# A change to a kernel

A Trainium2 kernel in raw Bass. Each change is traced through the code before it is run; then its result is given, and at the end why.

## The inputs

From the reference program:

~~~python
kernel_name = 'mk_lm_tower_d1_tok_ids1024_r4_e821d6'
~~~

The reference program's inputs, by name, type and shape:

~~~text
x: int32 [8, 512]
L0_tok_codebook: float32 [2048, 256]
L0_tok_W1: float32 [256, 1024]
L0_tok_b1: float32 [1024]
L0_tok_W2: float32 [1024, 256]
L0_tok_b2: float32 [256]
L0_attn_Wq: float32 [128, 1024]
L0_attn_Wk: float32 [128, 256]
L0_attn_Wv: float32 [128, 256]
L0_attn_Wo: float32 [1024, 256]
L0_attn_q_phase_angle: float32 [16]
L0_attn_alibi_log_slopes: float32 [16]
L0_ffn_U1: float32 [256, 64]
L0_ffn_V1: float32 [64, 1024]
L0_ffn_b1: float32 [1024]
L0_ffn_U2: float32 [1024, 64]
L0_ffn_V2: float32 [64, 256]
L0_ffn_b2: float32 [256]
~~~

## The kernel

This version passes the check below. Parts that the changes do not touch are left out, as marked.

~~~python
import concourse.bass as bass
from concourse import mybir
from contextlib import ExitStack
F32 = mybir.dt.float32
F32R = mybir.dt.float32r
I32 = mybir.dt.int32
U32 = mybir.dt.uint32
ALU = mybir.AluOpType
ACT = mybir.ActivationFunctionType
P = 128
ROWS, DIM, HID = 2048, 256, 1024
B, T = 8, 512
NT = T // P
HEADS, D, KVH = 16, 64, 4
REP = HEADS // KVH
PAIRS = HEADS // 2
RANK, FF = 64, 1024
KD = DIM // P
KH = HID // P
KF = FF // P
EPS = 1e-5
TRI = T * (NT + 1) // 2
MASKED = 1e30
LEAST_SLOPE = 1e-10
Q_AT = {3: 0, 0: 512, 2: 640, 1: 1024}
K_AT = {0: 0, 1: 512, 3: 896, 2: 1024}
Q_ORDER = (3, 2, 0, 1)
UNITS = ((3,), (2, 0), (1,))
UNIT_AT = {3: 0, 2: 0, 0: 384, 1: 0}
UNIT_OF = {3: 0, 2: 1, 0: 1, 1: 2}
UNIT_DONE = (1, 3, 4)
class Count:
    def __init__(self, sem, per, first=0):
        self.sem, self.per, self.first = sem, per, first
    def at(self, i, k):
        return i * self.per + (k + self.first)
def bank_waits(uses, released):
    order = {name: k + 1 for k, name in enumerate(released)}
    last = {bank: order[name] - len(released) for name, bank in uses}
    out = {}
    for name, bank in uses:
        out[name] = last[bank]
        last[bank] = order[name]
    return out
def lm_tower(nc, x, codebook, W1, b1, W2, b2, Wq, Wk, Wv, Wo, angle, log_slope, U1, V1, c1, U2, V2, c2, out):
    table = nc.dram_tensor("token_table", (ROWS, DIM), F32, kind="Internal").ap()
    with ExitStack() as ctx:
        def sem(name):
            return ctx.enter_context(nc.semaphore(name))
        def sb(name, shape, dt=F32):
            return ctx.enter_context(nc.sbuf_tensor(name, shape, dt))
        ident = sb("ident", [P, P])
        causal = sb("causal", [P, TRI])
        slope = sb("slope", [P, HEADS])
        wq_hi, wq_lo = sb("wq_hi", [P, HEADS * D], F32R), sb("wq_lo", [P, HEADS * D], F32R)
        wk_hi, wk_lo = sb("wk_hi", [P, KVH, 2, D], F32R), sb("wk_lo", [P, KVH, 2, D], F32R)
        wv_hi, wv_lo = sb("wv_hi", [P, KVH * D], F32R), sb("wv_lo", [P, KVH * D], F32R)
        wo_hi, wo_lo = sb("wo_hi", [P, PAIRS, DIM], F32R), sb("wo_lo", [P, PAIRS, DIM], F32R)
        u1_hi, u1_lo = sb("u1_hi", [P, KD, 2, RANK], F32R), sb("u1_lo", [P, KD, 2, RANK], F32R)
        v1_hi, v1_lo = sb("v1_hi", [P, FF], F32R), sb("v1_lo", [P, FF], F32R)
        u2_both = sb("u2_both", [P, KF, 2 * RANK], F32R)
        v2_hi, v2_lo = sb("v2_hi", [P, DIM], F32R), sb("v2_lo", [P, DIM], F32R)
        c1_col = sb("c1_col", [P, KF])
        c2_row = sb("c2_row", [P, DIM])
        ps = ctx.enter_context(nc.psum_tensor("ps", [P, 8 * 512], F32))
        def bank(n):
            return ps[:, n * 512:(n + 1) * 512]
# ... lines 68 to 71 left out
def token_table(nc, part, env):
    g = env
    bank, ident, causal = g["bank"], g["ident"], g["causal"]
    def a_bank(n):
        return bank(3 + n)
    def v_bank(n):
        return bank(6 + n)
    def sem(name):
        return part.enter_context(nc.semaphore(name))
    def sb(name, shape, dt=F32):
        return part.enter_context(nc.sbuf_tensor(name, shape, dt))
    CH = 512
    NC = ROWS // CH
    w1_f, w2_f = sb("w1_f", [P, KD, HID]), sb("w2_f", [P, KH, DIM])
    w1_hi, w1_lo = sb("w1_hi", [P, KD, HID], F32R), sb("w1_lo", [P, KD, HID], F32R)
    w2_hi, w2_lo = sb("w2_hi", [P, KH, DIM], F32R), sb("w2_lo", [P, KH, DIM], F32R)
    b1_col, b2_row = sb("b1_col", [P, KH]), sb("b2_row", [P, DIM])
    wq_f, rot, rot2 = sb("wq_f", [P, HEADS * D]), sb("rot", [P, HEADS * D]), sb("rot2", [P, HEADS * D])
    wk_f, wv_f, wo_f = sb("wk_f", [P, KVH * D]), sb("wv_f", [P, KVH * D]), sb("wo_f", [P, PAIRS, DIM])
    u1_f, v1_f, u2_f, v2_f = (sb("u1_f", [P, KD, RANK]), sb("v1_f", [P, FF]), sb("u2_f", [P, KF, RANK]),
                              sb("v2_f", [P, DIM]))
    ang, turns_i, turns = sb("ang", [P, HEADS]), sb("turns_i", [P, HEADS], I32), sb("turns", [P, HEADS])
    sin_t, half, cos_t, inv = sb("sin_t", [P, HEADS]), sb("half", [P, HEADS]), sb("cos_t", [P, HEADS]), sb("inv", [P, HEADS])
    ls = sb("ls", [P, HEADS])
    key_i = sb("key_i", [P, T], I32)
    rows = sb("rows", [P, NT, DIM])
    ct_hi, ct_lo = sb("ct_hi", [P, KD, CH], F32R), sb("ct_lo", [P, KD, CH], F32R)
    hid = sb("hid", [P, 2, CH])
    hid_hi, hid_lo = sb("hid_hi", [P, KH, CH], F32R), sb("hid_lo", [P, KH, CH], F32R)
    made = sb("made", [P, NT, DIM])
    w1_in, w2_in, b_in, rows_in, ang_in, rest_in = (sem("w1_in"), sem("w2_in"), sem("b_in"), sem("rows_in"),
                                                    sem("ang_in"), sem("rest_in"))
    w1_hi_done, w2_hi_done, w_done = sem("w1_hi_done"), sem("w2_hi_done"), sem("w_done")
    ident_done, pool_step, v_step, trig_in, trig_out = (sem("ident_done"), sem("pool_step"), sem("v_step"),
                                                        sem("trig_in"), sem("trig_out"))
    stored = sem("stored")
    v_uses = [("ct0", 0), ("ct1", 1), ("row0", 0), ("row1", 1)]
    v_wait = bank_waits(v_uses, [n for n, _ in v_uses])
    a_wait = bank_waits([(m, m % 3) for m in range(KH)], range(KH))
    ct_full, ct_hi_done, v_free = Count(sem("ct_full"), 2), Count(sem("ct_hi_done"), 2), Count(sem("v_free"), 4, 2)
    hid_full, hid_made, hid_split = Count(sem("hid_full"), KH), Count(sem("hid_made"), KH, 3), Count(sem("hid_split"), KH, 2)
    hid_hi_done = Count(sem("hid_hi_done"), KH)
    row_full, stores = Count(sem("row_full"), 2), Count(stored, 16, 16)
    rows_free, rows_got = Count(sem("rows_free"), 1, 1), Count(rows_in, 16)
    def twice(t, n):
        return t.rearrange("p (n d) -> p n d", n=n).unsqueeze(2).broadcast_to([P, n, 2, D])
    with nc.Block() as block:
        @block.sync
        def _(sp):
            sp.sem_inc(stored, 16)
            sp.dma_start(w1_f[:, :, :], g["W1"].rearrange("(k p) n -> p k n", p=P)).then_inc(w1_in, 16)
            sp.dma_start(b1_col[:, :], g["b1"].rearrange("(k p) -> p k", p=P), allow_slow_non_contiguous=True).then_inc(b_in, 16)
            sp.dma_start(b2_row[:, :], g["b2"].partition_broadcast(P)).then_inc(b_in, 16)
            sp.dma_start(w2_f[:, :, :], g["W2"].rearrange("(k p) n -> p k n", p=P)).then_inc(w2_in, 16)
            for i in range(NC):
                sp.wait_ge(rows_free.sem, rows_free.at(i, 0))
                sp.dma_start(rows[:, :, :], g["codebook"][bass.ds(i * CH, CH), :].rearrange("(t p) n -> p t n", p=P))\
                    .then_inc(rows_in, 16)
                sp.wait_ge(v_free.sem, v_free.at(i, 4))
                sp.dma_start(g["table"][bass.ds(i * CH, CH), :].rearrange("(t p) n -> p t n", p=P), made[:, :, :])\
                    .then_inc(stored, 16)
            sp.wait_ge(stored, 16 * NC + 16)
        @block.gpsimd
        def _(pool):
            pool.dma_start(ang[:, :], g["angle"].partition_broadcast(P)).then_inc(ang_in, 16)
            pool.dma_start(ls[:, :], g["log_slope"].partition_broadcast(P)).then_inc(ang_in, 16)
            pool.dma_start(wq_f[:, :], g["Wq"]).then_inc(ang_in, 16)
            pool.dma_start(wk_f[:, :], g["Wk"]).then_inc(rest_in, 16)
            pool.dma_start(wv_f[:, :], g["Wv"]).then_inc(rest_in, 16)
            pool.dma_start(wo_f[:, :, :], g["Wo"].rearrange("(k p) n -> p k n", p=P)).then_inc(rest_in, 16)
            pool.dma_start(u1_f[:, :, :], g["U1"].rearrange("(k p) n -> p k n", p=P)).then_inc(rest_in, 16)
            pool.dma_start(v1_f[0:RANK, :], g["V1"]).then_inc(rest_in, 16)
            pool.dma_start(v1_f[RANK:P, :], g["V1"]).then_inc(rest_in, 16)
            pool.dma_start(u2_f[:, :, :], g["U2"].rearrange("(k p) n -> p k n", p=P)).then_inc(rest_in, 16)
            pool.dma_start(v2_f[0:RANK, :], g["V2"]).then_inc(rest_in, 16)
            pool.dma_start(v2_f[RANK:P, :], g["V2"]).then_inc(rest_in, 16)
            pool.dma_start(g["c1_col"][:, :], g["c1"].rearrange("(k p) -> p k", p=P), allow_slow_non_contiguous=True).then_inc(rest_in, 16)
            pool.dma_start(g["c2_row"][:, :], g["c2"].partition_broadcast(P)).then_inc(rest_in, 16)
            steps = [0]
            def step(ins):
                steps[0] += 1
                ins.then_inc(pool_step, 1)
                pool.wait_ge(pool_step, steps[0])
# ... lines 155 to 157 left out
            step(pool.iota(key_i[:, :], pattern=[[1, T]], base=0, channel_multiplier=0))
# ... lines 159 to 164 left out
            pool.wait_ge(rest_in, 16 * 11)
            flat = lambda t: t[:, :, :].rearrange("p a b -> p (a b)")
            for hi, lo, full in ((g["wk_hi"][:, :, :, :], g["wk_lo"][:, :, :, :], twice(wk_f[:, :], KVH)), (g["wv_hi"][:, :], g["wv_lo"][:, :], wv_f[:, :]),
                                 (flat(g["wo_hi"]), flat(g["wo_lo"]), flat(wo_f)), (g["u1_hi"][:, :, :, :], g["u1_lo"][:, :, :, :], twice(flat(u1_f), KD)),
                                 (g["v1_hi"][:, :], g["v1_lo"][:, :], v1_f[:, :]),
                                 (g["u2_both"][:, :, 0:RANK], g["u2_both"][:, :, RANK:2 * RANK], u2_f[:, :, :]),
                                 (g["v2_hi"][:, :], g["v2_lo"][:, :], v2_f[:, :])):
                step(pool.tensor_scalar(hi, full, 1.0, 1.0, ALU.mult, ALU.mult))
                step(pool.tensor_tensor(lo, full, hi.bitcast(F32), ALU.subtract))
        @block.scalar
        def _(act):
            act.sem_inc(hid_made.sem, 3)
            act.wait_ge(w1_in, 16)
            for k in range(KD):
                act.activation(w1_hi[:, k, :], w1_f[:, k, :], ACT.Copy).then_inc(w1_hi_done, 1)
            act.wait_ge(trig_in, 1)
            act.activation(sin_t[:, :], ang[:, :], ACT.Sin).then_inc(trig_out, 1)
            act.activation(half[:, :], ang[:, :], ACT.Sin, scale=0.5).then_inc(trig_out, 1)
            act.activation(g["slope"][:, :], ls[:, :], ACT.Exp).then_inc(trig_out, 1)
            act.wait_ge(w2_in, 16)
            for k in range(2):
                act.activation(w2_hi[:, 4 * k:4 * k + 4, :], w2_f[:, 4 * k:4 * k + 4, :], ACT.Copy).then_inc(w2_hi_done, 1)
            act.wait_ge(b_in, 32)
            for i in range(NC):
                for k in range(KD):
                    act.wait_ge(ct_full.sem, ct_full.at(i, k + 1))
                    act.activation(ct_hi[:, k, :], v_bank(k), ACT.Copy).then_inc(ct_hi_done.sem, 1)
                for m in range(KH):
                    act.wait_ge(hid_split.sem, hid_split.at(i, m - 1))
                    act.wait_ge(hid_full.sem, hid_full.at(i, m + 1))
                    act.activation(hid[:, m % 2, :], a_bank(m % 3), ACT.Gelu_apprx_tanh, bias=b1_col[:, m:m + 1])\
                        .then_inc(hid_made.sem, 1)
        @block.vector
        def _(dve):
            steps = [0]
            def step(ins):
                steps[0] += 1
                ins.then_inc(v_step, 1)
                dve.wait_ge(v_step, steps[0])
            dve.sem_inc(v_free.sem, 2)
            dve.sem_inc(hid_split.sem, 2)
            dve.wait_ge(w1_in, 16)
            for k in range(KD):
                dve.wait_ge(w1_hi_done, k + 1)
                dve.tensor_tensor(w1_lo[:, k, :], w1_f[:, k, :], w1_hi[:, k, :].bitcast(F32), ALU.subtract)\
                    .then_inc(w_done, 1)
            dve.wait_ge(ang_in, 48)
# ... lines 212 to 216 left out
            dve.wait_ge(w2_in, 16)
            for k in range(2):
                dve.wait_ge(w2_hi_done, k + 1)
                dve.tensor_tensor(w2_lo[:, 4 * k:4 * k + 4, :], w2_f[:, 4 * k:4 * k + 4, :],
                                  w2_hi[:, 4 * k:4 * k + 4, :].bitcast(F32), ALU.subtract).then_inc(w_done, 1)
            dve.wait_ge(trig_out, 3)
            step(dve.tensor_tensor(cos_t[:, :], half[:, :], half[:, :], ALU.mult))
            step(dve.tensor_scalar(cos_t[:, :], cos_t[:, :], -2.0, 1.0, ALU.mult, ALU.add))
            step(dve.tensor_scalar(g["slope"][:, :], g["slope"][:, :], LEAST_SLOPE, None, ALU.max))
            step(dve.reciprocal(inv[:, :], g["slope"][:, :]))
            step(dve.tensor_scalar(inv[:, :], inv[:, :], -float(D) ** -0.5, None, ALU.mult))
            step(dve.tensor_tensor(cos_t[:, :], cos_t[:, :], inv[:, :], ALU.mult))
            step(dve.tensor_tensor(sin_t[:, :], sin_t[:, :], inv[:, :], ALU.mult))
            pairs = lambda t, e: t[:, :].rearrange("p (h d e) -> p h d e", h=HEADS, e=2)[:, :, :, e]
            wide = lambda t: t[:, :].unsqueeze(2).broadcast_to([P, HEADS, D // 2])
            step(dve.tensor_tensor(pairs(rot, 0), pairs(wq_f, 0), wide(cos_t), ALU.mult))
            step(dve.tensor_tensor(pairs(rot2, 0), pairs(wq_f, 1), wide(sin_t), ALU.mult))
            step(dve.tensor_tensor(pairs(rot, 1), pairs(wq_f, 0), wide(sin_t), ALU.mult))
            step(dve.tensor_tensor(pairs(rot2, 1), pairs(wq_f, 1), wide(cos_t), ALU.mult))
            step(dve.tensor_tensor(pairs(rot, 0), pairs(rot, 0), pairs(rot2, 0), ALU.subtract))
            step(dve.tensor_tensor(pairs(rot, 1), pairs(rot, 1), pairs(rot2, 1), ALU.add))
            step(dve.tensor_copy(g["wq_hi"][:, :], rot[:, :]))
            step(dve.tensor_tensor(g["wq_lo"][:, :], rot[:, :], g["wq_hi"][:, :].bitcast(F32), ALU.subtract))
            dve.wait_ge(b_in, 32)
            for i in range(NC):
                for k in range(KD):
                    dve.wait_ge(ct_hi_done.sem, ct_hi_done.at(i, k + 1))
                    dve.tensor_tensor(ct_lo[:, k, :], v_bank(k), ct_hi[:, k, :].bitcast(F32), ALU.subtract)\
                        .then_inc(v_free.sem, 1)
                for m in range(KH):
                    dve.wait_ge(hid_made.sem, hid_made.at(i, m + 1))
                    dve.tensor_copy(hid_hi[:, m, :], hid[:, m % 2, :]).then_inc(hid_hi_done.sem, 1)
                    dve.wait_ge(hid_hi_done.sem, hid_hi_done.at(i, m + 1))
                    dve.tensor_tensor(hid_lo[:, m, :], hid[:, m % 2, :], hid_hi[:, m, :].bitcast(F32), ALU.subtract)\
                        .then_inc(hid_split.sem, 1)
                dve.wait_ge(stored, stores.at(i, 0))
                for n in range(2):
                    dve.wait_ge(row_full.sem, row_full.at(i, n + 1))
                    ins = dve.tensor_tensor(made[:, 2 * n:2 * n + 2, :],
                                            v_bank(n).rearrange("p (t n) -> p t n", t=2),
                                            b2_row[:, :].unsqueeze(1).broadcast_to([P, 2, DIM]), ALU.add)
                    ins.then_inc(v_free.sem, 1)
        @block.tensor
        def _(pe):
            pe.sem_inc(rows_free.sem, 1)
            pe.wait_ge(ident_done, 1)
            for i in range(NC):
                pe.wait_ge(rows_in, rows_got.at(i, 16))
                for k in range(KD):
                    pe.wait_ge(v_free.sem, v_free.at(i, v_wait[f"ct{k}"]))
                    for t in range(NT):
                        mm = pe.transpose(v_bank(k)[:, t * P:(t + 1) * P], rows[:, t, k * P:(k + 1) * P], ident[:, :])
                    mm.then_inc(ct_full.sem, 1)
                pe.wait_ge(v_free.sem, v_free.at(i, 2))
                pe.sem_inc(rows_free.sem, 1)
                pe.wait_ge(w_done, 2)
                for m in range(KH):
                    pe.wait_ge(hid_made.sem, hid_made.at(i, a_wait[m]))
                    products = [(w, c) for k in range(KD) for w, c in ((w1_hi[:, k, :], ct_hi[:, k, :]),
                                                                      (w1_lo[:, k, :], ct_hi[:, k, :]),
                                                                      (w1_hi[:, k, :], ct_lo[:, k, :]))]
                    for n, (w, c) in enumerate(products):
                        mm = pe.matmul(a_bank(m % 3), w[:, m * P:(m + 1) * P], c, start=n == 0, stop=n == len(products) - 1)
                    mm.then_inc(hid_full.sem, 1)
                pe.wait_ge(w_done, 4)
                pe.wait_ge(hid_split.sem, hid_split.at(i, KH))
                for n in range(2):
                    pe.wait_ge(v_free.sem, v_free.at(i, v_wait[f"row{n}"]))
                    for t in (2 * n, 2 * n + 1):
                        dst = v_bank(n)[:, (t % 2) * DIM:(t % 2 + 1) * DIM]
                        for m in range(KH):
                            hh, hl = hid_hi[:, m, t * P:(t + 1) * P], hid_lo[:, m, t * P:(t + 1) * P]
                            pe.matmul(dst, hh, w2_hi[:, m, :], start=m == 0, stop=False)
                            pe.matmul(dst, hh, w2_lo[:, m, :], start=False, stop=False)
                            mm = pe.matmul(dst, hl, w2_hi[:, m, :], start=False, stop=m == KH - 1)
                    mm.then_inc(row_full.sem, 1)
ALL = B * HEADS
SLOTS = ALL + HEADS
O_RING = 10
FF_RING = 3
LAG = 2
P_RING = LAG + 1
# ... lines 299 to 332 left out
def layer(nc, part, env):
    g = env
    ident, causal, slope, bank = g["ident"], g["causal"], g["slope"], g["bank"]
    def sem(name):
        return part.enter_context(nc.semaphore(name))
    def sb(name, shape, dt=F32):
        return part.enter_context(nc.sbuf_tensor(name, shape, dt))
    idx = sb("idx", [P, NT], I32)
# ... lines 341 to 360 left out
    o_bank, a_bank, c_bank = bank(5), bank(6), bank(7)
    start, idx_in, rows_in, stored = sem("start"), sem("idx_in"), sem("rows_in"), sem("stored")
# ... lines 363 to 381 left out
    before = {}
    for kinds in ("qkxvf", "wyugd"):
        uses = [use for use in every if use[0] in kinds and (use[0] != "g" or use[2] == 0)]
# ... lines 385 to 394 left out
    with nc.Block() as block:
        @block.sync
        def _(sp):
            for b in range(B):
                sp.wait_ge(d_added, 2 * b + 2)
                sp.dma_start(g["out"][b:b + 1, :, :].rearrange("a (t p) n -> p (a t) n", p=P), h[:, b % 3, :, :])\
                    .then_inc(stored, 16)
            sp.wait_ge(stored, 16 * B)
        @block.gpsimd
        def _(pool):
            def gather(b):
                if b >= 1:
                    pool.wait_ge(rows_in, 16 * NT * b)
                pool.dma_start(idx[:, :], g["x"][b:b + 1, :].rearrange("a (t p) -> p (a t)", p=P),
                               allow_slow_non_contiguous=True).then_inc(idx_in, 16)
                if b >= 3:
                    pool.wait_ge(stored, 16 * (b - 2))
                pool.wait_ge(idx_in, 16 * (b + 1))
                for t in range(NT):
                    pool.indirect_dma_start(out=h[:, b % 3, t, :], out_offset=None, in_=g["table"],
                                            in_offset=bass.IndirectOffsetOnAxis(ap=idx[:, t:t + 1].bitcast(U32), axis=0),
                                            bounds_check=ROWS - 1).then_inc(rows_in, 16)
            def root(name):
                pool.wait_ge(var_done, norm_no[name])
                pool.tensor_tensor(guess[:, :], var[:, :], minus_half[:, :], ALU.pow).then_inc(guess_done, 1)
# ... lines 420 to 526 left out
            def step(ins):
                done[0] += 1
                ins.then_inc(v_step, 1)
            def stepped():
                dve.wait_ge(v_step, done[0])
# ... lines 532 to 675 left out
            def turn_rows(dst, k):
                for t in range(NT):
                    mm = pe.transpose(dst[:, t * P:(t + 1) * P], xn[:, t, k * P:(k + 1) * P], ident[:, :])
                return mm
# ... lines 680 to 789 left out
_INS = ["x", "L0_tok_codebook", "L0_tok_W1", "L0_tok_b1", "L0_tok_W2", "L0_tok_b2", "L0_attn_Wq", "L0_attn_Wk",
        "L0_attn_Wv", "L0_attn_Wo", "L0_attn_q_phase_angle", "L0_attn_alibi_log_slopes", "L0_ffn_U1", "L0_ffn_V1",
        "L0_ffn_b1", "L0_ffn_U2", "L0_ffn_V2", "L0_ffn_b2"]
_OUT = ((B, T, DIM), "float32")
def kernel(**inputs):
# ... lines 795 to 800 left out
    for name in _INS:
        a = _np.ascontiguousarray(inputs[name])
        arrays[f"in_{name}_dram"] = a
        args.append(nc.dram_tensor(f"in_{name}_dram", a.shape, _mybir.dt.from_np(a.dtype), kind="ExternalInput").ap())
    shape, dtype = _OUT
    args.append(nc.dram_tensor("out_dram", shape, _mybir.dt.from_np(_np.dtype(dtype)), kind="ExternalOutput").ap())
# ... lines 807 to 810 left out
~~~

## The check

Each version is built for the chip and then run in the instruction-level simulator with its race detector on. The run must end, and the outputs must be finite and agree with the reference within bounds. A version can fail by a data race, a semaphore race, a deadlock, NaN or inf, wrong values, a read of memory that it has not written, or a refusal by the build. The simulator fills memory that was never written with NaN and refuses most reads of bytes that still belong to an earlier tile. The race detector takes semaphore waits and drains, with what follows from them, as order. Queue order serves between TensorE's matmuls and transposes, except in the row-tile case below; on another engine it does not order a compute instruction's write after an earlier compute instruction's read, whatever the distance. It also counts as data races, when nothing orders them, two engines on one PSUM bank and 32-partition quadrant, reads included; two matmuls from different row tiles of one tiling mode into one bank and quadrant; and two Pool instructions in which different Q7 cores both read or both write the same 16 partitions, the cores being counted from each operand's start partition. A wait on an engine's compute instruction covers its earlier compute instructions. Most reads of SBUF or PSUM bytes last written under another tensor's name are refused, padding included.

## Change 1, to the kernel above

~~~diff
--- before.py
+++ after.py
@@ -29,19 +29,6 @@
 UNIT_AT = {3: 0, 2: 0, 0: 384, 1: 0}
 UNIT_OF = {3: 0, 2: 1, 0: 1, 1: 2}
 UNIT_DONE = (1, 3, 4)
-class Count:
-    def __init__(self, sem, per, first=0):
-        self.sem, self.per, self.first = sem, per, first
-    def at(self, i, k):
-        return i * self.per + (k + self.first)
-def bank_waits(uses, released):
-    order = {name: k + 1 for k, name in enumerate(released)}
-    last = {bank: order[name] - len(released) for name, bank in uses}
-    out = {}
-    for name, bank in uses:
-        out[name] = last[bank]
-        last[bank] = order[name]
-    return out
 def lm_tower(nc, x, codebook, W1, b1, W2, b2, Wq, Wk, Wv, Wo, angle, log_slope, U1, V1, c1, U2, V2, c2, out):
     table = nc.dram_tensor("token_table", (ROWS, DIM), F32, kind="Internal").ap()
     with ExitStack() as ctx:
@@ -52,6 +39,7 @@
         ident = sb("ident", [P, P])
         causal = sb("causal", [P, TRI])
         slope = sb("slope", [P, HEADS])
+        idx = sb("idx", [P, B, NT], I32)
         wq_hi, wq_lo = sb("wq_hi", [P, HEADS * D], F32R), sb("wq_lo", [P, HEADS * D], F32R)
         wk_hi, wk_lo = sb("wk_hi", [P, KVH, 2, D], F32R), sb("wk_lo", [P, KVH, 2, D], F32R)
         wv_hi, wv_lo = sb("wv_hi", [P, KVH * D], F32R), sb("wv_lo", [P, KVH * D], F32R)
@@ -71,17 +59,15 @@
             layer(nc, part, locals())
 def token_table(nc, part, env):
     g = env
-    bank, ident, causal = g["bank"], g["ident"], g["causal"]
-    def a_bank(n):
-        return bank(3 + n)
-    def v_bank(n):
-        return bank(6 + n)
+    bank, ident, causal, slope = g["bank"], g["ident"], g["causal"], g["slope"]
     def sem(name):
         return part.enter_context(nc.semaphore(name))
     def sb(name, shape, dt=F32):
         return part.enter_context(nc.sbuf_tensor(name, shape, dt))
     CH = 512
     NC = ROWS // CH
+    STEPS = NC * KH
+    BEHIND, HID_RING = 2, 4
     w1_f, w2_f = sb("w1_f", [P, KD, HID]), sb("w2_f", [P, KH, DIM])
     w1_hi, w1_lo = sb("w1_hi", [P, KD, HID], F32R), sb("w1_lo", [P, KD, HID], F32R)
     w2_hi, w2_lo = sb("w2_hi", [P, KH, DIM], F32R), sb("w2_lo", [P, KH, DIM], F32R)
@@ -94,59 +80,69 @@
     sin_t, half, cos_t, inv = sb("sin_t", [P, HEADS]), sb("half", [P, HEADS]), sb("cos_t", [P, HEADS]), sb("inv", [P, HEADS])
     ls = sb("ls", [P, HEADS])
     key_i = sb("key_i", [P, T], I32)
-    rows = sb("rows", [P, NT, DIM])
-    ct_hi, ct_lo = sb("ct_hi", [P, KD, CH], F32R), sb("ct_lo", [P, KD, CH], F32R)
+    rows = sb("rows", [P, 2, NT, DIM])
+    ct_hi, ct_lo = sb("ct_hi", [P, 2, KD, CH], F32R), sb("ct_lo", [P, 2, KD, CH], F32R)
     hid = sb("hid", [P, 2, CH])
-    hid_hi, hid_lo = sb("hid_hi", [P, KH, CH], F32R), sb("hid_lo", [P, KH, CH], F32R)
+    hid_hi, hid_lo = sb("hid_hi", [P, HID_RING, CH], F32R), sb("hid_lo", [P, HID_RING, CH], F32R)
     made = sb("made", [P, NT, DIM])
-    w1_in, w2_in, b_in, rows_in, ang_in, rest_in = (sem("w1_in"), sem("w2_in"), sem("b_in"), sem("rows_in"),
-                                                    sem("ang_in"), sem("rest_in"))
-    w1_hi_done, w2_hi_done, w_done = sem("w1_hi_done"), sem("w2_hi_done"), sem("w_done")
+    w1_in, w2_in = [sem(f"w1_in{k}") for k in range(KD)], [sem(f"w2_in{k}") for k in range(4)]
+    rows_in, b_in = [sem(f"rows_in{n}") for n in range(2)], sem("b_in")
+    ang_in, wq_in, rest_in, idx_in, stored = sem("ang_in"), sem("wq_in"), sem("rest_in"), sem("idx_in"), sem("stored")
+    w1_high, w1_low, w2_high, w2_low = sem("w1_high"), sem("w1_low"), sem("w2_high"), sem("w2_low")
     ident_done, pool_step, v_step, trig_in, trig_out = (sem("ident_done"), sem("pool_step"), sem("v_step"),
                                                         sem("trig_in"), sem("trig_out"))
-    stored = sem("stored")
-    v_uses = [("ct0", 0), ("ct1", 1), ("row0", 0), ("row1", 1)]
-    v_wait = bank_waits(v_uses, [n for n, _ in v_uses])
-    a_wait = bank_waits([(m, m % 3) for m in range(KH)], range(KH))
-    ct_full, ct_hi_done, v_free = Count(sem("ct_full"), 2), Count(sem("ct_hi_done"), 2), Count(sem("v_free"), 4, 2)
-    hid_full, hid_made, hid_split = Count(sem("hid_full"), KH), Count(sem("hid_made"), KH, 3), Count(sem("hid_split"), KH, 2)
-    hid_hi_done = Count(sem("hid_hi_done"), KH)
-    row_full, stores = Count(sem("row_full"), 2), Count(stored, 16, 16)
-    rows_free, rows_got = Count(sem("rows_free"), 1, 1), Count(rows_in, 16)
+    rest_high = sem("rest_high")
+    ct_full, ct_high, ct_low = sem("ct_full"), sem("ct_high"), sem("ct_low")
+    hid_full, hid_made, hid_high, hid_low, hid_used = (sem("hid_full"), sem("hid_made"), sem("hid_high"), sem("hid_low"),
+                                                       sem("hid_used"))
+    row_half, row_kept = sem("row_half"), sem("row_kept")
+    def hid_bank(n):
+        return bank(n % 2)
+    def ct_bank(k):
+        return bank(2 + k)
+    def row_bank(t):
+        return bank(4 + t)[:, 0:DIM]
     def twice(t, n):
         return t.rearrange("p (n d) -> p n d", n=n).unsqueeze(2).broadcast_to([P, n, 2, D])
+    flat = lambda t: t[:, :, :].rearrange("p a b -> p (a b)")
+    halves = {8: (g["wk_hi"][:, :, :, :], g["wk_lo"][:, :, :, :], twice(wk_f[:, :], KVH)),
+              9: (g["wv_hi"][:, :], g["wv_lo"][:, :], wv_f[:, :]),
+              10: (g["u1_hi"][:, :, :, :], g["u1_lo"][:, :, :, :], twice(flat(u1_f), KD)),
+              11: (g["v1_hi"][:, :], g["v1_lo"][:, :], v1_f[:, :]),
+              12: (g["u2_both"][:, :, 0:RANK], g["u2_both"][:, :, RANK:2 * RANK], u2_f[:, :, :]),
+              13: (g["v2_hi"][:, :], g["v2_lo"][:, :], v2_f[:, :]),
+              14: (g["wo_hi"][:, 0:4, :], g["wo_lo"][:, 0:4, :], wo_f[:, 0:4, :]),
+              15: (g["wo_hi"][:, 4:8, :], g["wo_lo"][:, 4:8, :], wo_f[:, 4:8, :])}
     with nc.Block() as block:
         @block.sync
         def _(sp):
-            sp.sem_inc(stored, 16)
-            sp.dma_start(w1_f[:, :, :], g["W1"].rearrange("(k p) n -> p k n", p=P)).then_inc(w1_in, 16)
-            sp.dma_start(b1_col[:, :], g["b1"].rearrange("(k p) -> p k", p=P), allow_slow_non_contiguous=True).then_inc(b_in, 16)
+            def load_rows(i):
+                if i >= 2:
+                    sp.wait_ge(ct_full, KD * (i - 1))
+                sp.dma_start(rows[:, i % 2, :, :], g["codebook"][i * CH:(i + 1) * CH, :].rearrange("(t p) n -> p t n", p=P))\
+                    .then_inc(rows_in[i % 2], 16)
+            load_rows(0)
+            for k in range(KD):
+                sp.dma_start(w1_f[:, k, :], g["W1"][k * P:(k + 1) * P, :]).then_inc(w1_in[k], 16)
+                if k == 0:
+                    sp.dma_start(b1_col[:, :], g["b1"].rearrange("(k p) -> p k", p=P), allow_slow_non_contiguous=True)\
+                        .then_inc(b_in, 16)
+            for k in range(4):
+                sp.dma_start(w2_f[:, 2 * k:2 * k + 2, :], g["W2"][2 * k * P:(2 * k + 2) * P, :]
+                             .rearrange("(k p) n -> p k n", p=P)).then_inc(w2_in[k], 16)
             sp.dma_start(b2_row[:, :], g["b2"].partition_broadcast(P)).then_inc(b_in, 16)
-            sp.dma_start(w2_f[:, :, :], g["W2"].rearrange("(k p) n -> p k n", p=P)).then_inc(w2_in, 16)
+            for i in range(1, NC):
+                load_rows(i)
             for i in range(NC):
-                sp.wait_ge(rows_free.sem, rows_free.at(i, 0))
-                sp.dma_start(rows[:, :, :], g["codebook"][bass.ds(i * CH, CH), :].rearrange("(t p) n -> p t n", p=P))\
-                    .then_inc(rows_in, 16)
-                sp.wait_ge(v_free.sem, v_free.at(i, 4))
-                sp.dma_start(g["table"][bass.ds(i * CH, CH), :].rearrange("(t p) n -> p t n", p=P), made[:, :, :])\
-                    .then_inc(stored, 16)
-            sp.wait_ge(stored, 16 * NC + 16)
+                for n in range(2):
+                    sp.wait_ge(row_kept, 2 * i + n + 1)
+                    at = i * CH + n * 2 * P
+                    sp.dma_start(g["table"][at:at + 2 * P, :].rearrange("(t p) n -> p t n", p=P),
+                                 made[:, 2 * n:2 * n + 2, :]).then_inc(stored, 16)
+            sp.wait_ge(idx_in, 16)
+            sp.wait_ge(stored, 16 * 2 * NC)
         @block.gpsimd
         def _(pool):
-            pool.dma_start(ang[:, :], g["angle"].partition_broadcast(P)).then_inc(ang_in, 16)
-            pool.dma_start(ls[:, :], g["log_slope"].partition_broadcast(P)).then_inc(ang_in, 16)
-            pool.dma_start(wq_f[:, :], g["Wq"]).then_inc(ang_in, 16)
-            pool.dma_start(wk_f[:, :], g["Wk"]).then_inc(rest_in, 16)
-            pool.dma_start(wv_f[:, :], g["Wv"]).then_inc(rest_in, 16)
-            pool.dma_start(wo_f[:, :, :], g["Wo"].rearrange("(k p) n -> p k n", p=P)).then_inc(rest_in, 16)
-            pool.dma_start(u1_f[:, :, :], g["U1"].rearrange("(k p) n -> p k n", p=P)).then_inc(rest_in, 16)
-            pool.dma_start(v1_f[0:RANK, :], g["V1"]).then_inc(rest_in, 16)
-            pool.dma_start(v1_f[RANK:P, :], g["V1"]).then_inc(rest_in, 16)
-            pool.dma_start(u2_f[:, :, :], g["U2"].rearrange("(k p) n -> p k n", p=P)).then_inc(rest_in, 16)
-            pool.dma_start(v2_f[0:RANK, :], g["V2"]).then_inc(rest_in, 16)
-            pool.dma_start(v2_f[RANK:P, :], g["V2"]).then_inc(rest_in, 16)
-            pool.dma_start(g["c1_col"][:, :], g["c1"].rearrange("(k p) -> p k", p=P), allow_slow_non_contiguous=True).then_inc(rest_in, 16)
-            pool.dma_start(g["c2_row"][:, :], g["c2"].partition_broadcast(P)).then_inc(rest_in, 16)
             steps = [0]
             def step(ins):
                 steps[0] += 1
@@ -155,6 +151,8 @@
             step(pool.memset(ident[:, :], 0.0))
             pool.affine_select(out=ident[:, :], in_=ident[:, :], compare_op=ALU.not_equal, fill=1.0, base=0,
                                pattern=[[-1, P]], channel_multiplier=1).then_inc(ident_done, 1)
+            pool.dma_start(ang[:, :], g["angle"].partition_broadcast(P)).then_inc(ang_in, 16)
+            pool.dma_start(ls[:, :], g["log_slope"].partition_broadcast(P)).then_inc(ang_in, 16)
             step(pool.iota(key_i[:, :], pattern=[[1, T]], base=0, channel_multiplier=0))
             for q in range(NT):
                 n = P * (q + 1)
@@ -162,38 +160,55 @@
                 step(pool.affine_select(out=causal[:, Q_AT[q]:Q_AT[q] + n], in_=causal[:, Q_AT[q]:Q_AT[q] + n],
                                         compare_op=ALU.is_ge, fill=MASKED, base=P * q, pattern=[[-1, n]],
                                         channel_multiplier=1))
-            pool.wait_ge(rest_in, 16 * 11)
-            flat = lambda t: t[:, :, :].rearrange("p a b -> p (a b)")
-            for hi, lo, full in ((g["wk_hi"][:, :, :, :], g["wk_lo"][:, :, :, :], twice(wk_f[:, :], KVH)), (g["wv_hi"][:, :], g["wv_lo"][:, :], wv_f[:, :]),
-                                 (flat(g["wo_hi"]), flat(g["wo_lo"]), flat(wo_f)), (g["u1_hi"][:, :, :, :], g["u1_lo"][:, :, :, :], twice(flat(u1_f), KD)),
-                                 (g["v1_hi"][:, :], g["v1_lo"][:, :], v1_f[:, :]),
-                                 (g["u2_both"][:, :, 0:RANK], g["u2_both"][:, :, RANK:2 * RANK], u2_f[:, :, :]),
-                                 (g["v2_hi"][:, :], g["v2_lo"][:, :], v2_f[:, :])):
-                step(pool.tensor_scalar(hi, full, 1.0, 1.0, ALU.mult, ALU.mult))
-                step(pool.tensor_tensor(lo, full, hi.bitcast(F32), ALU.subtract))
+            pool.wait_ge(w1_in[KD - 1], 16)
+            pool.dma_start(wq_f[:, :], g["Wq"]).then_inc(wq_in, 16)
+            pool.dma_start(wk_f[:, :], g["Wk"]).then_inc(rest_in, 16)
+            pool.dma_start(wv_f[:, :], g["Wv"]).then_inc(rest_in, 16)
+            pool.dma_start(u1_f[:, :, :], g["U1"].rearrange("(k p) n -> p k n", p=P)).then_inc(rest_in, 16)
+            pool.dma_start(v1_f[0:RANK, :], g["V1"]).then_inc(rest_in, 16)
+            pool.dma_start(v1_f[RANK:P, :], g["V1"]).then_inc(rest_in, 16)
+            pool.dma_start(u2_f[:, :, :], g["U2"].rearrange("(k p) n -> p k n", p=P)).then_inc(rest_in, 16)
+            pool.dma_start(v2_f[0:RANK, :], g["V2"]).then_inc(rest_in, 16)
+            pool.dma_start(v2_f[RANK:P, :], g["V2"]).then_inc(rest_in, 16)
+            pool.dma_start(wo_f[:, :, :], g["Wo"].rearrange("(k p) n -> p k n", p=P)).then_inc(rest_in, 16)
+            pool.dma_start(g["c1_col"][:, :], g["c1"].rearrange("(k p) -> p k", p=P), allow_slow_non_contiguous=True).then_inc(rest_in, 16)
+            pool.dma_start(g["c2_row"][:, :], g["c2"].partition_broadcast(P)).then_inc(rest_in, 16)
+            pool.dma_start(g["idx"][:, :, :], g["x"].rearrange("b (t p) -> p b t", p=P),
+                           allow_slow_non_contiguous=True).then_inc(idx_in, 16)
         @block.scalar
         def _(act):
-            act.sem_inc(hid_made.sem, 3)
-            act.wait_ge(w1_in, 16)
+            def ct_highs(i):
+                for k in range(KD):
+                    act.wait_ge(ct_full, KD * i + k + 1)
+                    if i >= 2:
+                        act.wait_ge(hid_full, KH * (i - 1))
+                    act.activation(ct_hi[:, i % 2, k, :], ct_bank(k), ACT.Copy).then_inc(ct_high, 1)
+            ct_highs(0)
             for k in range(KD):
-                act.activation(w1_hi[:, k, :], w1_f[:, k, :], ACT.Copy).then_inc(w1_hi_done, 1)
+                act.wait_ge(w1_in[k], 16)
+                act.activation(w1_hi[:, k, :], w1_f[:, k, :], ACT.Copy).then_inc(w1_high, 1)
             act.wait_ge(trig_in, 1)
             act.activation(sin_t[:, :], ang[:, :], ACT.Sin).then_inc(trig_out, 1)
             act.activation(half[:, :], ang[:, :], ACT.Sin, scale=0.5).then_inc(trig_out, 1)
-            act.activation(g["slope"][:, :], ls[:, :], ACT.Exp).then_inc(trig_out, 1)
-            act.wait_ge(w2_in, 16)
-            for k in range(2):
-                act.activation(w2_hi[:, 4 * k:4 * k + 4, :], w2_f[:, 4 * k:4 * k + 4, :], ACT.Copy).then_inc(w2_hi_done, 1)
-            act.wait_ge(b_in, 32)
-            for i in range(NC):
-                for k in range(KD):
-                    act.wait_ge(ct_full.sem, ct_full.at(i, k + 1))
-                    act.activation(ct_hi[:, k, :], v_bank(k), ACT.Copy).then_inc(ct_hi_done.sem, 1)
-                for m in range(KH):
-                    act.wait_ge(hid_split.sem, hid_split.at(i, m - 1))
-                    act.wait_ge(hid_full.sem, hid_full.at(i, m + 1))
-                    act.activation(hid[:, m % 2, :], a_bank(m % 3), ACT.Gelu_apprx_tanh, bias=b1_col[:, m:m + 1])\
-                        .then_inc(hid_made.sem, 1)
+            act.activation(slope[:, :], ls[:, :], ACT.Exp).then_inc(trig_out, 1)
+            for n in range(STEPS):
+                i, m = divmod(n, KH)
+                if n < 4:
+                    act.wait_ge(w2_in[n], 16)
+                    act.activation(w2_hi[:, 2 * n:2 * n + 2, :], w2_f[:, 2 * n:2 * n + 2, :], ACT.Copy).then_inc(w2_high, 1)
+                if n == 0:
+                    act.wait_ge(b_in, 32)
+                act.wait_ge(hid_full, n + 1)
+                if n >= 2:
+                    act.wait_ge(hid_low, n - 1)
+                act.activation(hid[:, n % 2, :], hid_bank(n), ACT.Gelu_apprx_tanh, bias=b1_col[:, m:m + 1])\
+                    .then_inc(hid_made, 1)
+                if m == 3 and i + 1 < NC:
+                    ct_highs(i + 1)
+                if n in halves:
+                    hi, _, full = halves[n]
+                    act.wait_ge(rest_in, 16 * 11)
+                    act.activation(hi, full, ACT.Copy).then_inc(rest_high, 1)
         @block.vector
         def _(dve):
             steps = [0]
@@ -201,95 +216,134 @@
                 steps[0] += 1
                 ins.then_inc(v_step, 1)
                 dve.wait_ge(v_step, steps[0])
-            dve.sem_inc(v_free.sem, 2)
-            dve.sem_inc(hid_split.sem, 2)
-            dve.wait_ge(w1_in, 16)
-            for k in range(KD):
-                dve.wait_ge(w1_hi_done, k + 1)
-                dve.tensor_tensor(w1_lo[:, k, :], w1_f[:, k, :], w1_hi[:, k, :].bitcast(F32), ALU.subtract)\
-                    .then_inc(w_done, 1)
-            dve.wait_ge(ang_in, 48)
+            def ct_lows(i):
+                for k in range(KD):
+                    dve.wait_ge(ct_high, KD * i + k + 1)
+                    dve.tensor_tensor(ct_lo[:, i % 2, k, :], ct_bank(k), ct_hi[:, i % 2, k, :].bitcast(F32), ALU.subtract)\
+                        .then_inc(ct_low, 1)
+            def keep_rows(i):
+                for n in range(2):
+                    if i >= 1:
+                        dve.wait_ge(stored, 16 * 2 * i)
+                    if n == 0:
+                        dve.wait_ge(row_half, i + 1)
+                    else:
+                        dve.wait_ge(hid_used, KH * (i + 1))
+                    both = g["ps"][:, (4 + 2 * n) * 512:(6 + 2 * n) * 512].rearrange("p (t c) -> p t c", t=2)[:, :, 0:DIM]
+                    dve.tensor_tensor(made[:, 2 * n:2 * n + 2, :], both,
+                                      b2_row[:, :].unsqueeze(1).broadcast_to([P, 2, DIM]), ALU.add).then_inc(row_kept, 1)
+            pairs = lambda t, e: t[:, :].rearrange("p (h d e) -> p h d e", h=HEADS, e=2)[:, :, :, e]
+            wide = lambda t: t[:, :].unsqueeze(2).broadcast_to([P, HEADS, D // 2])
+            ct_lows(0)
+            dve.wait_ge(ang_in, 32)
             step(dve.tensor_scalar(turns_i[:, :], ang[:, :], 0.15915494309189535, None, ALU.mult))
             step(dve.tensor_copy(turns[:, :], turns_i[:, :]))
             for part_of_turn in (6.28125, 1.93500518798828125e-3, 3.01991598e-7):
                 step(dve.scalar_tensor_tensor(ang[:, :], turns[:, :], -part_of_turn, ang[:, :], ALU.mult, ALU.add))
             dve.tensor_scalar(ang[:, :], ang[:, :], 3.1415925, -3.1415925, ALU.min, ALU.max).then_inc(trig_in, 1)
-            dve.wait_ge(w2_in, 16)
-            for k in range(2):
-                dve.wait_ge(w2_hi_done, k + 1)
-                dve.tensor_tensor(w2_lo[:, 4 * k:4 * k + 4, :], w2_f[:, 4 * k:4 * k + 4, :],
-                                  w2_hi[:, 4 * k:4 * k + 4, :].bitcast(F32), ALU.subtract).then_inc(w_done, 1)
-            dve.wait_ge(trig_out, 3)
-            step(dve.tensor_tensor(cos_t[:, :], half[:, :], half[:, :], ALU.mult))
-            step(dve.tensor_scalar(cos_t[:, :], cos_t[:, :], -2.0, 1.0, ALU.mult, ALU.add))
-            step(dve.tensor_scalar(g["slope"][:, :], g["slope"][:, :], LEAST_SLOPE, None, ALU.max))
-            step(dve.reciprocal(inv[:, :], g["slope"][:, :]))
-            step(dve.tensor_scalar(inv[:, :], inv[:, :], -float(D) ** -0.5, None, ALU.mult))
-            step(dve.tensor_tensor(cos_t[:, :], cos_t[:, :], inv[:, :], ALU.mult))
-            step(dve.tensor_tensor(sin_t[:, :], sin_t[:, :], inv[:, :], ALU.mult))
-            pairs = lambda t, e: t[:, :].rearrange("p (h d e) -> p h d e", h=HEADS, e=2)[:, :, :, e]
-            wide = lambda t: t[:, :].unsqueeze(2).broadcast_to([P, HEADS, D // 2])
-            step(dve.tensor_tensor(pairs(rot, 0), pairs(wq_f, 0), wide(cos_t), ALU.mult))
-            step(dve.tensor_tensor(pairs(rot2, 0), pairs(wq_f, 1), wide(sin_t), ALU.mult))
-            step(dve.tensor_tensor(pairs(rot, 1), pairs(wq_f, 0), wide(sin_t), ALU.mult))
-            step(dve.tensor_tensor(pairs(rot2, 1), pairs(wq_f, 1), wide(cos_t), ALU.mult))
-            step(dve.tensor_tensor(pairs(rot, 0), pairs(rot, 0), pairs(rot2, 0), ALU.subtract))
-            step(dve.tensor_tensor(pairs(rot, 1), pairs(rot, 1), pairs(rot2, 1), ALU.add))
-            step(dve.tensor_copy(g["wq_hi"][:, :], rot[:, :]))
-            step(dve.tensor_tensor(g["wq_lo"][:, :], rot[:, :], g["wq_hi"][:, :].bitcast(F32), ALU.subtract))
-            dve.wait_ge(b_in, 32)
-            for i in range(NC):
-                for k in range(KD):
-                    dve.wait_ge(ct_hi_done.sem, ct_hi_done.at(i, k + 1))
-                    dve.tensor_tensor(ct_lo[:, k, :], v_bank(k), ct_hi[:, k, :].bitcast(F32), ALU.subtract)\
-                        .then_inc(v_free.sem, 1)
-                for m in range(KH):
-                    dve.wait_ge(hid_made.sem, hid_made.at(i, m + 1))
-                    dve.tensor_copy(hid_hi[:, m, :], hid[:, m % 2, :]).then_inc(hid_hi_done.sem, 1)
-                    dve.wait_ge(hid_hi_done.sem, hid_hi_done.at(i, m + 1))
-                    dve.tensor_tensor(hid_lo[:, m, :], hid[:, m % 2, :], hid_hi[:, m, :].bitcast(F32), ALU.subtract)\
-                        .then_inc(hid_split.sem, 1)
-                dve.wait_ge(stored, stores.at(i, 0))
-                for n in range(2):
-                    dve.wait_ge(row_full.sem, row_full.at(i, n + 1))
-                    ins = dve.tensor_tensor(made[:, 2 * n:2 * n + 2, :],
-                                            v_bank(n).rearrange("p (t n) -> p t n", t=2),
-                                            b2_row[:, :].unsqueeze(1).broadcast_to([P, 2, DIM]), ALU.add)
-                    ins.then_inc(v_free.sem, 1)
+            for k in range(KD):
+                dve.wait_ge(w1_high, k + 1)
+                dve.tensor_tensor(w1_lo[:, k, :], w1_f[:, k, :], w1_hi[:, k, :].bitcast(F32), ALU.subtract)\
+                    .then_inc(w1_low, 1)
+            for n in range(STEPS):
+                i, m = divmod(n, KH)
+                if n < 4:
+                    at = slice(2 * n, 2 * n + 2)
+                    dve.wait_ge(w2_high, n + 1)
+                    dve.tensor_tensor(w2_lo[:, at, :], w2_f[:, at, :], w2_hi[:, at, :].bitcast(F32), ALU.subtract)\
+                        .then_inc(w2_low, 1)
+                dve.wait_ge(hid_made, n + 1)
+                if n >= HID_RING:
+                    dve.wait_ge(hid_used, n - HID_RING + 1)
+                dve.tensor_copy(hid_hi[:, n % HID_RING, :], hid[:, n % 2, :]).then_inc(hid_high, 1)
+                dve.wait_ge(hid_high, n + 1)
+                dve.tensor_tensor(hid_lo[:, n % HID_RING, :], hid[:, n % 2, :], hid_hi[:, n % HID_RING, :].bitcast(F32),
+                                  ALU.subtract).then_inc(hid_low, 1)
+                if i >= 1 and m == BEHIND - 1:
+                    keep_rows(i - 1)
+                if m == 3 and i + 1 < NC:
+                    ct_lows(i + 1)
+                if n in halves:
+                    hi, lo, full = halves[n]
+                    dve.wait_ge(rest_high, n - 7)
+                    dve.tensor_tensor(lo, full, hi.bitcast(F32), ALU.subtract)
+                if n == 16:
+                    dve.wait_ge(trig_out, 3)
+                    step(dve.tensor_tensor(cos_t[:, :], half[:, :], half[:, :], ALU.mult))
+                    step(dve.tensor_scalar(cos_t[:, :], cos_t[:, :], -2.0, 1.0, ALU.mult, ALU.add))
+                    step(dve.tensor_scalar(slope[:, :], slope[:, :], LEAST_SLOPE, None, ALU.max))
+                    step(dve.reciprocal(inv[:, :], slope[:, :]))
+                if n == 17:
+                    step(dve.tensor_scalar(inv[:, :], inv[:, :], -float(D) ** -0.5, None, ALU.mult))
+                    step(dve.tensor_tensor(cos_t[:, :], cos_t[:, :], inv[:, :], ALU.mult))
+                    step(dve.tensor_tensor(sin_t[:, :], sin_t[:, :], inv[:, :], ALU.mult))
+                if n == 18:
+                    dve.wait_ge(wq_in, 16)
+                    step(dve.tensor_tensor(pairs(rot, 0), pairs(wq_f, 0), wide(cos_t), ALU.mult))
+                if n == 20:
+                    step(dve.tensor_tensor(pairs(rot2, 0), pairs(wq_f, 1), wide(sin_t), ALU.mult))
+                if n == 21:
+                    step(dve.tensor_tensor(pairs(rot, 1), pairs(wq_f, 0), wide(sin_t), ALU.mult))
+                if n == 22:
+                    step(dve.tensor_tensor(pairs(rot2, 1), pairs(wq_f, 1), wide(cos_t), ALU.mult))
+                if n == 23:
+                    step(dve.tensor_tensor(pairs(rot, 0), pairs(rot, 0), pairs(rot2, 0), ALU.subtract))
+                if n == 24:
+                    step(dve.tensor_tensor(pairs(rot, 1), pairs(rot, 1), pairs(rot2, 1), ALU.add))
+                if n == 26:
+                    step(dve.tensor_copy(g["wq_hi"][:, :], rot[:, :]))
+                if n == 27:
+                    dve.tensor_tensor(g["wq_lo"][:, :], rot[:, :], g["wq_hi"][:, :].bitcast(F32), ALU.subtract)
+            keep_rows(NC - 1)
         @block.tensor
         def _(pe):
-            pe.sem_inc(rows_free.sem, 1)
+            def turn_rows(i):
+                pe.wait_ge(rows_in[i % 2], 16 * (i // 2 + 1))
+                if i >= 1:
+                    pe.wait_ge(ct_low, KD * i)
+                for k in range(KD):
+                    for t in range(NT):
+                        mm = pe.transpose(ct_bank(k)[:, t * P:(t + 1) * P], rows[:, i % 2, t, k * P:(k + 1) * P], ident[:, :])
+                    mm.then_inc(ct_full, 1)
+            def first_product(n):
+                i, m = divmod(n, KH)
+                if m == 0:
+                    pe.wait_ge(ct_low, KD * (i + 1))
+                if n >= 2:
+                    pe.wait_ge(hid_made, n - 1)
+                cols = slice(m * P, (m + 1) * P)
+                for k in range(KD):
+                    if n == 0:
+                        pe.wait_ge(w1_low, k + 1)
+                    pe.matmul(hid_bank(n), w1_hi[:, k, cols], ct_hi[:, i % 2, k, :], start=k == 0, stop=False)
+                    pe.matmul(hid_bank(n), w1_lo[:, k, cols], ct_hi[:, i % 2, k, :], start=False, stop=False)
+                    mm = pe.matmul(hid_bank(n), w1_hi[:, k, cols], ct_lo[:, i % 2, k, :], start=False, stop=k == KD - 1)
+                mm.then_inc(hid_full, 1)
+            def second_product(n):
+                i, m = divmod(n, KH)
+                pe.wait_ge(hid_low, n + 1)
+                if i == 0:
+                    pe.wait_ge(w2_low, m // 2 + 1)
+                for t in range(NT):
+                    if m == 0 and i >= 1:
+                        pe.wait_ge(row_kept, 2 * (i - 1) + t // 2 + 1)
+                    at = slice(t * P, (t + 1) * P)
+                    hi, lo = hid_hi[:, n % HID_RING, at], hid_lo[:, n % HID_RING, at]
+                    pe.matmul(row_bank(t), hi, w2_hi[:, m, :], start=m == 0, stop=False, skip_group_check=True)
+                    pe.matmul(row_bank(t), hi, w2_lo[:, m, :], start=False, stop=False, skip_group_check=True)
+                    mm = pe.matmul(row_bank(t), lo, w2_hi[:, m, :], start=False, stop=m == KH - 1, skip_group_check=True)
+                    if m == KH - 1 and t == 1:
+                        mm.then_inc(row_half, 1)
+                mm.then_inc(hid_used, 1)
             pe.wait_ge(ident_done, 1)
-            for i in range(NC):
-                pe.wait_ge(rows_in, rows_got.at(i, 16))
-                for k in range(KD):
-                    pe.wait_ge(v_free.sem, v_free.at(i, v_wait[f"ct{k}"]))
-                    for t in range(NT):
-                        mm = pe.transpose(v_bank(k)[:, t * P:(t + 1) * P], rows[:, t, k * P:(k + 1) * P], ident[:, :])
-                    mm.then_inc(ct_full.sem, 1)
-                pe.wait_ge(v_free.sem, v_free.at(i, 2))
-                pe.sem_inc(rows_free.sem, 1)
-                pe.wait_ge(w_done, 2)
-                for m in range(KH):
-                    pe.wait_ge(hid_made.sem, hid_made.at(i, a_wait[m]))
-                    products = [(w, c) for k in range(KD) for w, c in ((w1_hi[:, k, :], ct_hi[:, k, :]),
-                                                                      (w1_lo[:, k, :], ct_hi[:, k, :]),
-                                                                      (w1_hi[:, k, :], ct_lo[:, k, :]))]
-                    for n, (w, c) in enumerate(products):
-                        mm = pe.matmul(a_bank(m % 3), w[:, m * P:(m + 1) * P], c, start=n == 0, stop=n == len(products) - 1)
-                    mm.then_inc(hid_full.sem, 1)
-                pe.wait_ge(w_done, 4)
-                pe.wait_ge(hid_split.sem, hid_split.at(i, KH))
-                for n in range(2):
-                    pe.wait_ge(v_free.sem, v_free.at(i, v_wait[f"row{n}"]))
-                    for t in (2 * n, 2 * n + 1):
-                        dst = v_bank(n)[:, (t % 2) * DIM:(t % 2 + 1) * DIM]
-                        for m in range(KH):
-                            hh, hl = hid_hi[:, m, t * P:(t + 1) * P], hid_lo[:, m, t * P:(t + 1) * P]
-                            pe.matmul(dst, hh, w2_hi[:, m, :], start=m == 0, stop=False)
-                            pe.matmul(dst, hh, w2_lo[:, m, :], start=False, stop=False)
-                            mm = pe.matmul(dst, hl, w2_hi[:, m, :], start=False, stop=m == KH - 1)
-                    mm.then_inc(row_full.sem, 1)
+            turn_rows(0)
+            for n in range(STEPS + BEHIND):
+                if n < STEPS:
+                    first_product(n)
+                if n % KH == 3 and n // KH + 1 < NC:
+                    turn_rows(n // KH + 1)
+                if n >= BEHIND:
+                    second_product(n - BEHIND)
 ALL = B * HEADS
 SLOTS = ALL + HEADS
 O_RING = 10
@@ -332,12 +386,11 @@
     return out
 def layer(nc, part, env):
     g = env
-    ident, causal, slope, bank = g["ident"], g["causal"], g["slope"], g["bank"]
+    ident, causal, slope, bank, idx = g["ident"], g["causal"], g["slope"], g["bank"], g["idx"]
     def sem(name):
         return part.enter_context(nc.semaphore(name))
     def sb(name, shape, dt=F32):
         return part.enter_context(nc.sbuf_tensor(name, shape, dt))
-    idx = sb("idx", [P, NT], I32)
     h = sb("h", [P, 3, NT, DIM])
     xn = sb("xn", [P, NT, DIM])
     stats, mv = sb("stats", [P, NT, 6]), sb("mv", [P, NT, 2])
@@ -359,7 +412,7 @@
     z_hi, z_lo = y_hi[:, 0, :], y_lo[:, 0, :]
     turn_ps = g["ps"][:, 2 * 512:2 * 512 + TRI]
     o_bank, a_bank, c_bank = bank(5), bank(6), bank(7)
-    start, idx_in, rows_in, stored = sem("start"), sem("idx_in"), sem("rows_in"), sem("stored")
+    start, rows_in, stored = sem("start"), sem("rows_in"), sem("stored")
     v_step = sem("v_step")
     var_done, guess_done, xn_done, c2_added = sem("var_done"), sem("guess_done"), sem("xn_done"), sem("c2_added")
     x_full, x_high, x_low = sem("x_full"), sem("x_high"), sem("x_low")
@@ -403,16 +456,11 @@
         @block.gpsimd
         def _(pool):
             def gather(b):
-                if b >= 1:
-                    pool.wait_ge(rows_in, 16 * NT * b)
-                pool.dma_start(idx[:, :], g["x"][b:b + 1, :].rearrange("a (t p) -> p (a t)", p=P),
-                               allow_slow_non_contiguous=True).then_inc(idx_in, 16)
                 if b >= 3:
                     pool.wait_ge(stored, 16 * (b - 2))
-                pool.wait_ge(idx_in, 16 * (b + 1))
                 for t in range(NT):
                     pool.indirect_dma_start(out=h[:, b % 3, t, :], out_offset=None, in_=g["table"],
-                                            in_offset=bass.IndirectOffsetOnAxis(ap=idx[:, t:t + 1].bitcast(U32), axis=0),
+                                            in_offset=bass.IndirectOffsetOnAxis(ap=idx[:, b, t:t + 1].bitcast(U32), axis=0),
                                             bounds_check=ROWS - 1).then_inc(rows_in, 16)
             def root(name):
                 pool.wait_ge(var_done, norm_no[name])
~~~

### Trace

1. The diff in order.
 - `Count` and `bank_waits` go.
 - `idx` becomes a shared `[P, B, NT]` tensor.
 - `rows`, `ct_hi` and `ct_lo` get two slots. `hid_hi` and `hid_lo` shrink from 8 slots to 4.
 - Semaphores become plain. `w1_in`, `w2_in` and `rows_in` become lists.
 - PSUM: hid in banks 0-1, ct in 2-3, rows in 4-7.
 - `halves` moves the weight splits from Pool to ScalarE and VectorE at n = 8..15.
 - SP loads per slice and stores half chunks. Pool reorders its loads and fetches all of `idx`.
 - ScalarE, VectorE and TensorE run 32 steps, with the second product 2 behind.
 - The layer drops its `idx` load, `idx_in`, and the wait `rows_in, 16 * NT * b`.

2. DMA counts. `rest_in` gets wk, wv, u1, v1 twice, u2, v2 twice, wo, c1, c2: 11 loads, and `16 * 11` = 176 is the full total. `ang_in` gets 2 loads and waits 32. `b_in` gets 2 and waits 32. `wq_in` and `idx_in` get 1 each. No partial total of these is waited for, which matters because the Trainium skill's DMA page says that intermediate values prove nothing about which bytes landed.

3. `rows` slots. Loads 0 and 2 share `rows_in[0]`. Can load 2 help the wait for 16? Load 2 follows `ct_full >= 2`, and turn 0 reaches that only after `rows_in[0] >= 16`. Load 3 waits for `ct_full >= 4`, so turn 1 has read slot 1. TensorE waits 16, 16, 32, 32. Both overwriting and counting are ordered.

4. ct banks 2 and 3. ScalarE reads bank 2+k after `ct_full >= 2i+k+1`, then VectorE after `ct_high`. Turn i+1 waits for `ct_low >= 2(i+1)`: turn 1 needs 2 and turn 3 needs 6. Each bank changes hands through a wait, so no collision.

5. `ct_hi` slot reuse. `ct_highs(2)` waits for `hid_full >= 8`, so first products 0..7 have read slot 0. VectorE's own earlier reads precede `ct_low`, for which those products waited. The `ct_lo` write follows `ct_high`, which inherits the same order. At i = 3 the value is 16, closing slot 1.

6. hid banks and ring. First product n waits for `hid_made >= n-1`, so item n-2 has left bank n%2. Gelu n waits for `hid_low >= n-1`, so `hid[n%2]` is free. VectorE at n = 4 waits for `hid_used >= 1`; at n = 31 for 28, item 27, which used the same slot 3. VectorE's own read of the old `hid_hi` slot is the subtraction that signals `hid_low`; TensorE waited for that before raising `hid_used`. Write-after-read on VectorE is therefore closed through TensorE.

7. Row banks. The accumulation now stays open through 8 interleaved steps. Does another `start` clear its bits? The PSUM page says that `first_mm` clears a whole bank by quadrants; `row_bank(t)` is `bank(4 + t)[:, 0:DIM]`, one group per bank, and hid and ct lie elsewhere. `start=m == 0` occurs once per chunk.

8. Row reads. `row_half` is raised by the last t = 1 product at m = 7, so banks 4-5 are complete. VectorE reads 6-7 after `hid_used >= 8(i+1)`. The next chunk's t = 0,1 wait for `row_kept >= 2i+1` and t = 2,3 for 2i+2 (i the chunk just kept). At n = 8 these are 1 and 2. The combined read spans two banks with 256 columns each, shape `[P, 2, 256]`, matching `made` and `b2_row`.

9. `made` and `stored`. `keep_rows(1)` waits for 32. Only stores 0 and 1 can have been issued, because store 2 needs `row_kept >= 3`. The second half repeats an already met 32. SP ends at 128 = 8 stores.

10. Deadlock, start. TensorE turns chunk 0; ScalarE and VectorE split it; the w1 halves follow; `trig_in` precedes ScalarE's sines. VectorE's range reduction needs only `ang_in`. Nothing circular.

11. Deadlock, n = 3. ScalarE after Gelu 3 waits for `ct_full` 4; TensorE makes it after first product 3, which needs `hid_made >= 2`. VectorE then gets `ct_high`. At n = 9 VectorE waits for `hid_used >= 8`: second product 7 runs in TensorE iteration 9 and needs `hid_low >= 8`, already given. Iteration 10 needs `row_kept`, which VectorE then supplies. Iterations 32 and 33 run second products 30 and 31, then `keep_rows(3)`. The chain advances.

12. Weights. Second product m waits for `w2_low >= m//2+1`; at m = 7 that is 4, raised at n = 3. First product 0 waits `w1_low` per k. VectorE reads `w1_f`, `w2_f` and `b2_row` without direct DMA waits; ScalarE's waits before `w1_high`, `w2_high` and `hid_made` carry them.

13. `halves`. ScalarE waits 176 once, writes hi and raises `rest_high`; VectorE waits n-7, which is 1 at n = 8 and 8 at n = 15. All operands are SBUF, and the hi and lo of `u2_both` are disjoint columns. The seven tensors all appear, `wo` in two parts. The lo writes and `wq_lo` carry no increment, but later VectorE increments up to `row_kept` 8 follow them, and SP waits for that.

14. Rotation at n = 16..27. Each `step` waits for itself; `trig_out` 3 and `wq_in` 16 precede their reads. The chain `cos_t`, `inv`, `sin_t`, `rot`, `rot2`, `wq_hi` keeps its old order.

15. Space. `rows` +4 KiB, ct +8 KiB, hid halves −16 KiB, `idx` +128 B: the first part shrinks. The layer grows by about 112 B.

16. `idx`. Pool's DMA writes `[P, 8, 4]` under the shared name; SP waits for `idx_in` 16 before the block ends. The gather reads column `[b, t]`, matching `b (t p) -> p b t`.

17. Removed `rows_in, 16 * NT * b`. It guarded `idx` reuse, now gone. It also kept gathers b-1 and b from sharing `rows_in` in flight. Can a consumer's 64 be met partly by gather 1? If `gather(0)` and `gather(1)` are called with nothing between, yes. The calls and the consumer's waits are left out; from b = 3 `stored` orders older gathers, and `root` waits for `var_done`. The printed lines do not establish overlap, so this stays a risk.

18. Weighing. The new first part closes at every reuse, and its tightest access, the row bank overwrite, is closed by `pe.wait_ge(row_kept, 2 * (i - 1) + t // 2 + 1)`. The remaining doubt is the shared `rows_in` count, which would fail as a semaphore race. The forecast is a pass, with that reservation.

Verdict before the run: it passes the check (chance of passing: 66 in 100).

### Result

The version passed the check.

## Why change 1 passed

A near version failed with a semaphore race:

~~~text
SemaphoreRace: Activation (I-148) waits for semaphore $100 w1_in >= 16, which can be met by SP (I-53) (incremented it to 16) and also by SP (I-55) (incremented it to 32): on hardware the wait may pass after either.
~~~

From that version to this one (the hunks that bear on the fault; 3 others are left out):

~~~diff
--- before.py
+++ after.py
@@ -86,5 +86,6 @@
     hid_hi, hid_lo = sb("hid_hi", [P, HID_RING, CH], F32R), sb("hid_lo", [P, HID_RING, CH], F32R)
     made = sb("made", [P, NT, DIM])
-    w1_in, w2_in, b_in, rows_in = sem("w1_in"), sem("w2_in"), sem("b_in"), sem("rows_in")
+    w1_in, w2_in = [sem(f"w1_in{k}") for k in range(KD)], [sem(f"w2_in{k}") for k in range(4)]
+    rows_in, b_in = [sem(f"rows_in{n}") for n in range(2)], sem("b_in")
     ang_in, wq_in, rest_in, idx_in, stored = sem("ang_in"), sem("wq_in"), sem("rest_in"), sem("idx_in"), sem("stored")
     w1_high, w1_low, w2_high, w2_low = sem("w1_high"), sem("w1_low"), sem("w2_high"), sem("w2_low")
@@ -120,19 +121,16 @@
                     sp.wait_ge(ct_full, KD * (i - 1))
                 sp.dma_start(rows[:, i % 2, :, :], g["codebook"][i * CH:(i + 1) * CH, :].rearrange("(t p) n -> p t n", p=P))\
-                    .then_inc(rows_in, 16)
+                    .then_inc(rows_in[i % 2], 16)
             load_rows(0)
             for k in range(KD):
-                sp.dma_start(w1_f[:, k, :], g["W1"][k * P:(k + 1) * P, :]).then_inc(w1_in, 16)
+                sp.dma_start(w1_f[:, k, :], g["W1"][k * P:(k + 1) * P, :]).then_inc(w1_in[k], 16)
                 if k == 0:
                     sp.dma_start(b1_col[:, :], g["b1"].rearrange("(k p) -> p k", p=P), allow_slow_non_contiguous=True)\
                         .then_inc(b_in, 16)
-            sp.wait_ge(w1_in, 16 * KD)
             for k in range(4):
                 sp.dma_start(w2_f[:, 2 * k:2 * k + 2, :], g["W2"][2 * k * P:(2 * k + 2) * P, :]
-                             .rearrange("(k p) n -> p k n", p=P)).then_inc(w2_in, 16)
-                sp.wait_ge(w2_in, 16 * k + 16)
+                             .rearrange("(k p) n -> p k n", p=P)).then_inc(w2_in[k], 16)
             sp.dma_start(b2_row[:, :], g["b2"].partition_broadcast(P)).then_inc(b_in, 16)
             for i in range(1, NC):
-                sp.wait_ge(rows_in, 16 * i)
                 load_rows(i)
             for i in range(NC):
@@ -188,5 +186,5 @@
             ct_highs(0)
             for k in range(KD):
-                act.wait_ge(w1_in, 16 * (k + 1))
+                act.wait_ge(w1_in[k], 16)
                 act.activation(w1_hi[:, k, :], w1_f[:, k, :], ACT.Copy).then_inc(w1_high, 1)
             act.wait_ge(trig_in, 1)
~~~

The easiest place to break was the load of W1 in two slices that are consumed one at a time. Here each slice has its own semaphore: `.then_inc(w1_in[k], 16)` on SP and `act.wait_ge(w1_in[k], 16)` on ScalarE. A value of 16 can then come only from the full increment of slice k.

The near version counted both slices on one `w1_in`, and ScalarE waited for `16 * (k + 1)`. Its message names the wait for 16, which SP's I-53 (to 16) or I-55 (to 32) could meet; these are the two slice loads, the only increments of `w1_in` in the code shown. Its `sp.wait_ge(w1_in, 16 * KD)` stood after both were issued, so it did not separate them.

The rule is in the message and in the Trainium skill's DMA page: the engines of a DMA finish independently, and two DMAs in flight on one semaphore can jointly reach 16 before the first has landed. `w2_in[k]` gets the same treatment, which lets the SP waits between the W2 loads go.

`rows_in[i % 2]` is shared by chunks i and i+2. There `sp.wait_ge(ct_full, KD * (i - 1))` holds load 2 until chunk 0 was transposed, hence after its wait for 16.

The trace in hindsight. The forecast was right. Step 3 decided it for the row loads by asking whether load 2 can help the wait for 16. The same question was never put to `w2_in`, nor to `w1_in`, where the near version failed: step 2's tally omits both, and step 12 relies on ScalarE's waits without counting them.

Two false statements. Step 10: range reduction "needs only `ang_in`"; it also stands behind `ct_lows(0)`, which waits for `ct_high` 1 and 2, still without a cycle. Step 13: "ScalarE waits 176 once"; the wait is issued eight times, at n = 8 to 15.

Step 17 rested on left-out layer lines. The pass settles its `rows_in` doubt for the checker only; the chip was not run.

To carry over. When one load is split into slices that are consumed separately, check for each partial wait whether another DMA on the same semaphore can be in flight; it needs its own semaphore or an issue held until that wait has passed or the increments that the wait counts have all arrived.
